# A change to a kernel

A Trainium2 kernel in raw Bass. Each change is traced through the code before it is run; then its result is given, and at the end why.

## The inputs

From the reference program:

~~~python
kernel_name = 'mk_macaron_d2_jaxref_r8_04b47e'
~~~

The reference program's inputs, by name, type and shape:

~~~text
L0_attn_x: float32 [8, 1024, 128]
L0_attn_W_in: float32 [128, 512]
L0_attn_conv_w: float32 [256, 1, 4]
L0_attn_W_x: float32 [256, 32]
L0_attn_W_dt: float32 [16, 256]
L0_attn_b_dt: float32 [256]
L0_attn_W_Bp: float32 [16, 256]
L0_attn_D_param: float32 [256]
L0_attn_W_out: float32 [256, 128]
L0_ffn_ln_w: float32 [128]
L0_ffn_Wg: float32 [128, 8]
L0_ffn_bg: float32 [8]
L0_ffn_W1a: float32 [8, 128, 512]
L0_ffn_b1a: float32 [8, 512]
L0_ffn_W1b: float32 [8, 128, 512]
L0_ffn_b1b: float32 [8, 512]
L0_ffn_W2: float32 [8, 512, 128]
L0_ffn_b2: float32 [8, 128]
L1_attn_in_proj_w: float32 [512, 128]
L1_attn_conv_w: float32 [256, 1, 4]
L1_attn_conv_b: float32 [256]
L1_attn_x_proj_w: float32 [192, 64]
L1_attn_dt_proj_w: float32 [256, 16]
L1_attn_dt_proj_b: float32 [256]
L1_attn_A_log: float32 [256, 16]
L1_attn_Dskip: float32 [256]
L1_attn_out_proj_w: float32 [128, 256]
L1_ffn_router_w: float32 [8, 128]
L1_ffn_w1: float32 [8, 128, 512]
L1_ffn_w2: float32 [8, 512, 128]
~~~

## The kernel

This version passes the check below. Parts that the changes do not touch are left out, as marked.

~~~python
import numpy as np
import concourse.bass as bass
from concourse import mybir
from contextlib import ExitStack, contextmanager
F32 = mybir.dt.float32
BF16 = mybir.dt.bfloat16
I32 = mybir.dt.int32
ALU = mybir.AluOpType
ACT = mybir.ActivationFunctionType
AX = mybir.AxisListType
P = 128
D = 128
SEQS = 8
SEQ = 1024
TOK = SEQS * SEQ
NT = TOK // P
E = 8
F = 512
FC = F // P
BLK = 256
NBLK = (2 * TOK + E * (BLK - 1)) // BLK
ROWS = NBLK * BLK
# ... lines 23 to 25 left out
RMS_EPS = float(np.finfo(np.float32).eps)
GRP = 4
EARLY = 3
NG = NT // GRP
# ... lines 30 to 36 left out
def two_slot_loop(eng, n, step):
    step(0, 0)
    step(1, 1)
    with eng.Fori(0, (n - 2) // 2) as i:
        step(i * 2 + 2, 0)
        step(i * 2 + 3, 1)
def slots_loop(eng, n, slots, step):
    for t in range(slots):
        step(t, t)
    with eng.Fori(1, n // slots) as i:
        for t in range(slots):
            step(i * slots + t, t)
def at(t, size=1):
    return slice(t * size, (t + 1) * size) if isinstance(t, int) else bass.ds(t * size, size)
# ... lines 51 to 54 left out
    def link(ins):
        count[0] += 1
        ins.then_inc(sem, 1)
        eng.wait_ge(sem, count[0])
    return link
@contextmanager
def layer_semaphores(nc):
    before = nc.snapshot_sems()
    yield
    nc.all_engine_barrier()
    nc.clear_and_free_semaphores(nc.allocated_since(before))
    nc.all_engine_barrier()
def load_and_constants(nc, c, x_dram):
    with ExitStack() as ctx:
        c.x_loaded = [nc.alloc_semaphore(f"x_loaded{q}") for q in range(NG // 2)]
        pool_step = nc.alloc_semaphore("const_pool_step")
# ... lines 71 to 77 stand in the diff
        beyond_i = ctx.enter_context(nc.sbuf_tensor("beyond_i", [P, ROWS // P], I32))
        block = ctx.enter_context(nc.Block())
        x_v = x_dram.rearrange("b s d -> (b s) d").rearrange("(j p) d -> p j d", p=P)
        @block.sync
        def _(sp):
            for q in range(NG // 2):
                sp.dma_start(c.x[:, at(q, 2 * GRP), :], x_v[:, at(q, 2 * GRP), :]).then_inc(c.x_loaded[q], 16)
        @block.gpsimd
        def _(pool):
            link = chain(pool, pool_step)
            link(nc.gpsimd.memset(c.ident[:, :], 0.0))
            link(nc.gpsimd.affine_select(out=c.ident[:, :], in_=c.ident[:, :], compare_op=ALU.not_equal,
                                         fill=1.0, base=0, pattern=[[-1, P]], channel_multiplier=1))
            link(nc.gpsimd.memset(c.earlier[:, :], 0.0))
            link(nc.gpsimd.affine_select(out=c.earlier[:, :], in_=c.earlier[:, :], compare_op=ALU.is_gt,
                                         fill=-1.0, base=0, pattern=[[1, P]], channel_multiplier=-1))
            link(nc.gpsimd.memset(c.ones_bf[:, :], 1.0))
            link(nc.gpsimd.memset(c.ones_f[:, :], 1.0))
            link(nc.gpsimd.memset(c.restart[:, :, :], 1.0))
# ... lines 97 to 103 stand in the diff
            link(nc.gpsimd.iota(beyond_i[:, :], pattern=[[P, ROWS // P]], base=2 * TOK, channel_multiplier=1))
        @block.vector
        def _(dve):
            dve.wait_ge(pool_step, 15)
            nc.vector.tensor_copy(c.expert_id[:, :, :], iota_i[:, :, :])
            nc.vector.tensor_copy(c.row_code[:, :], row_i[:, :])
            nc.vector.tensor_copy(c.block_row[:, :], blk_i[:, :])
            nc.vector.tensor_copy(c.low[:, :, :], low_i[:, :, :])
            nc.vector.tensor_copy(c.high[:, :, :], high_i[:, :, :])
            nc.vector.tensor_copy(c.tile_code[:, :, :, :], tile_i[:, :, :, :])
            nc.vector.tensor_copy(c.beyond[:, :], beyond_i[:, :])
def moe(nc, c, tag, gated, w, rows_before=False, by_token=False, cuts=(), add=0, pace=2, out=None):
    PACK = 3 * F + 2 * FC + D if gated else 2 * F
    W1A, W1B, B1A, B1B = 0, F, 2 * F, 2 * F + FC
    W2 = 2 * F + 2 * FC if gated else F
    B2 = W2 + F
    ends = tuple(cuts) + (NT,)
    S = len(ends)
    with ExitStack() as ctx:
        def sb(name, shape, dt=F32):
            return ctx.enter_context(nc.sbuf_tensor(f"{tag}_{name}", shape, dt))
# ... lines 125 to 127 left out
        gate_w = sb("gate_w", [D, E])
        weight, get_i = c.weight, c.get_i
        source = sb("source", [P, ROWS // P], I32)
        block_pack = sb("block_pack", [P, NBLK + 2], I32)
        w_loaded = sem("w_loaded")
        gate_loaded = sem("gate_loaded")
        if by_token:
            target = sb("target", [P, ROWS // P], I32)
        if gated:
            ln_w = sb("ln_w", [P, 1])
            gate_b = sb("gate_b", [P, E])
        packs_3d = packs[:, :, :]
        def loads(sp):
            for name, off, width in w["up"] + [(v, W2 + k * D, D) for k, v in enumerate(w["down"])]:
                sp.dma_start(packs_3d[:, :, off:off + width], name).then_inc(w_loaded, 16)
            if gated:
# ... lines 144 to 146 left out
                sp.dma_start(packs_3d[:, :, B2:B2 + D], w["b2"].rearrange("(a e) d -> a e d", a=1).to_broadcast([P, E, D])).then_inc(w_loaded, 16)
        DEEP = 8
        with ExitStack() as rc:
            def rsb(name, shape, dt=F32):
                return rc.enter_context(nc.sbuf_tensor(f"{tag}_{name}", shape, dt))
# ... lines 152 to 157 left out
            if not gated:
# ... lines 159 to 162 left out
            pos_i = rsb("pos_i", [P, 2, NT], I32)
            low_i = rsb("low_i", [P, 2, NT], I32)
            high_i = rsb("high_i", [P, 2, NT], I32)
            low = rsb("low", [P, NG, 2, GRP], BF16)
            high = rsb("high", [P, NG, 2, GRP], BF16)
# ... lines 168 to 171 left out
            xcT = rsb("xcT", [D, 2, GRP * P])
            L = rsb("L", [P, NT, E])
            oh = [rsb(f"oh{k}", [P, NT, E]) for k in range(2)]
            t8 = rsb("t8", [P, NT, E])
            u8 = rsb("u8", [P, NT, E])
            chosen = rsb("chosen", [P, NT, E], BF16)
            m = [rsb(f"m{k}", [P, NT]) for k in range(2)]
            place = rsb("place", [P, NT, E])
            shifted = [rsb(f"shifted{i}", [P, E, NT]) for i in range(2)] if S > 1 else None
            over = rsb("over", [P, E, NT])
            ind = rsb("ind", [P, NT])
            rank = rsb("rank", [P, NT])
            keep = rsb("keep", [P, NT])
            cum = rsb("cum", [P, E, NT])
            upto = rsb("upto", [P, S, E])
            upto_i = rsb("upto_i", [P, S, E], I32)
            size = rsb("size", [P, S, E])
# ... lines 189 to 203 stand in the diff
            dve_step = rsem("route_dve_step")
            transposed = rsem("transposed")
            copied = rsem("copied")
            logits_done = rsem("logits_done")
            logits_shifted = rsem("logits_shifted")
            exp_done = rsem("exp_done")
            chosen_ready = rsem("chosen_ready")
            counted = rsem("counted")
            xs_ready = rsem("xs_ready")
            xs_stored = [rsem(f"xs_stored{u}") for u in range(DEEP)]
            stat_done, moments_done, spread_ready = rsem("stat_done"), rsem("moments_done"), rsem("spread_ready")
            root_ready, scale_step, scales_ready = rsem("root_ready"), rsem("scale_step"), rsem("scales_ready")
            self_added = rsem("self_added")
            rows_here = [rsem(f"rows_here{u}") for u in range(4)]
            rows_added = rsem("rows_added")
# ... lines 219 to 224 stand in the diff
            block = rc.enter_context(nc.Block())
            @block.vector
            def _(dve):
                link = chain(dve, dve_step)
                gain, guard = (1.0 + RMS_EPS, RMS_EPS * LN_EPS) if gated else (1.0, LN_EPS)
                def add_rows(g):
                    dve.wait_ge(rows_here[g % 4], (g // 4 + 1) * 32)
                    for k in range(2):
                        if k == 1:
                            dve.wait_ge(rows_added, g * 2 * GRP + GRP)
                        for j in range(GRP):
                            t = g * GRP + j
                            nc.vector.scalar_tensor_tensor(
                                out=c.x[:, at(t), :], in0=got[:, g % 4, k, j, :].unsqueeze(1), scalar=weight[k][:, at(t)],
# ... lines 239 to 252 left out
                    nc.vector.tensor_scalar(spread[:, cols], moments[:, cols, 1], gain, guard, ALU.mult, ALU.add).then_inc(spread_ready, 1)
                def scales(n):
                    cols = at(n, 2 * GRP)
                    dve.wait_ge(root_ready, n + 1)
                    nc.vector.reciprocal(rstd[:, cols], spread[:, cols]).then_inc(scale_step, 1)
                    dve.wait_ge(scale_step, n * 2 + 1)
                    nc.vector.scalar_tensor_tensor(out=shift[:, cols], in0=moments[:, cols, 0], scalar=-1.0, in1=rstd[:, cols],
                                                   op0=ALU.mult, op1=ALU.mult).then_inc(scales_ready, 1)
                    if not gated:
                        nc.vector.tensor_scalar(own_gain[:, cols], rstd[:, cols], 0.5, 1.0, ALU.mult, ALU.add).then_inc(scales_ready, 1)
# ... lines 263 to 307 stand in the diff
                    dve.wait_ge(exp_done, 1)
                    link(nc.vector.tensor_scalar(keep[:, :], rank[:, :], 1.0, None, ALU.add))
                    link(nc.vector.reciprocal(keep[:, :], keep[:, :]))
                    link(nc.vector.tensor_scalar(weight[0][:, :], keep[:, :], 0.5, None, ALU.mult))
                    link(nc.vector.tensor_tensor(weight[1][:, :], weight[0][:, :], rank[:, :], ALU.mult))
                else:
                    link(nc.vector.tensor_tensor(ind[:, :], m[0][:, :], m[1][:, :], ALU.add))
                    link(nc.vector.reciprocal(keep[:, :], ind[:, :]))
                    for k in range(2):
                        link(nc.vector.scalar_tensor_tensor(out=weight[k][:, :], in0=m[k][:, :], scalar=0.5,
                                                            in1=keep[:, :], op0=ALU.mult, op1=ALU.mult))
                dve.wait_ge(counted, 1)
                link(nc.vector.tensor_tensor_scan(cum[:, :, :].rearrange("p e t -> p (e t)"), c.restart[:, :, :].rearrange("p e t -> p (e t)"),
                                                  tot_ps[:, :], 0.0, ALU.mult, ALU.add))
                for i, end in enumerate(ends):
                    if gated:
                        link(nc.vector.tensor_scalar(upto_i[:, i, :], cum[:, :, end - 1], float(BLK - 1), None, ALU.add))
                    else:
                        link(nc.vector.tensor_scalar(upto_i[:, i, :], cum[:, :, end - 1], float(CAP), float(BLK - 1), ALU.min, ALU.add))
                link(nc.vector.tensor_tensor(cum[:, :, :], cum[:, :, :], by_expert[0], ALU.add))
                link(nc.vector.tensor_scalar(upto_i[:, :, :], upto_i[:, :, :], BLK.bit_length() - 1, BLK.bit_length() - 1,
# ... lines 329 to 331 left out
                if S > 1:
                    link(nc.vector.tensor_tensor(size[:, 1:S, :], upto[:, 1:S, :], upto[:, 0:S - 1, :], ALU.subtract))
                link(nc.vector.tensor_tensor_scan(run_end[:, :, :].rearrange("p i e -> p (i e)"), c.ones_f[:, 0:S * E],
                                                  size[:, :, :].rearrange("p i e -> p (i e)"), 0.0, ALU.mult, ALU.add))
                link(nc.vector.tensor_tensor(offset[:, :, :], run_end[:, :, :], upto[:, :, :], ALU.subtract))
                if S > 1:
                    link(nc.vector.tensor_tensor(further[:, 1:S, :], offset[:, 1:S, :], offset[:, 0:S - 1, :], ALU.subtract))
                def over_tiles(v):
                    return v.unsqueeze(2).to_broadcast([P, E, NT])
                if not gated:
                    link(nc.vector.tensor_scalar(over[:, :, :], cum[:, :, :], float(CAP), DROPPED, ALU.is_ge, ALU.mult))
                    link(nc.vector.tensor_tensor(cum[:, :, :], cum[:, :, :], over[:, :, :], ALU.add))
                for i in range(1, S):
                    link(nc.vector.tensor_tensor(over[:, :, :], cum[:, :, :], over_tiles(upto[:, i - 1, :]), ALU.is_ge))
# ... lines 346 to 348 left out
                if S > 1:
                    link(nc.vector.tensor_tensor(cum[:, :, :], cum[:, :, :], shifted[(S - 1) % 2][:, :, :], ALU.add))
                link(nc.vector.tensor_tensor(place[:, :, :], cum[:, :, :].rearrange("p e t -> p t e"),
                                             offset[:, 0, :].unsqueeze(1).to_broadcast([P, NT, E]), ALU.add))
                for k in range(2):
                    link(nc.vector.tensor_tensor(t8[:, :, :], oh[k][:, :, :], place[:, :, :], ALU.mult))
                    link(nc.vector.tensor_reduce(pos[:, k, :], t8[:, :, :], AX.X, ALU.add))
                link(nc.vector.tensor_copy(pos_i[:, :, :], pos[:, :, :]))
                if not by_token:
                    for k in range(2):
                        link(nc.vector.scalar_tensor_tensor(out=get_i[k][:, :], in0=pos[:, k, :], scalar=DROPPED,
                                                            in1=pos[:, k, :], op0=ALU.is_lt, op1=ALU.mult))
                link(nc.vector.tensor_scalar(high_i[:, :, :], pos_i[:, :, :], P.bit_length() - 1, None, ALU.logical_shift_right))
                link(nc.vector.tensor_scalar(low_i[:, :, :], pos_i[:, :, :], P - 1, None, ALU.bitwise_and))
                link(nc.vector.tensor_copy(high[:, :, :, :], high_i[:, :, :].rearrange("p k (g j) -> p g k j", j=GRP)))
                link(nc.vector.tensor_copy(low[:, :, :, :], low_i[:, :, :].rearrange("p k (g j) -> p g k j", j=GRP)))
                for g in range(NG):
                    wait(dve, marks_used, g - 1)
                    nc.vector.tensor_tensor(is_high[:, g % 2, :, :, :], c.high[:, :, :].unsqueeze(1).to_broadcast([P, GRP, ROWS // P, 2]),
                                            over_columns(high[:, g, :, :], ROWS // P), ALU.is_equal).then_inc(high_ready, 1)
                    nc.vector.tensor_tensor(is_low[:, g % 2, :, :, :], c.low[:, :, :].unsqueeze(1).to_broadcast([P, GRP, P, 2]),
                                            over_columns(low[:, g, :, :], P), ALU.is_equal).then_inc(low_ready, 1)
                    dve.wait_ge(high_ready, g + 1)
                    nc.vector.tensor_tensor(coded[:, g % 2, 0, :, :, :], is_high[:, g % 2, :, :, :],
                                            over_columns(c.tile_code[:, g, :, :], ROWS // P), ALU.mult).then_inc(tiles_coded, 1)
                if not gated:
# ... lines 375 to 388 stand in the diff
                link(nc.vector.tensor_tensor(value, value, src_ps[:, 1, :], ALU.add))
# ... lines 390 to 395 stand in the diff
                    link(nc.vector.tensor_tensor(target[:, :], code, padding, ALU.add))
            @block.tensor
            def _(pe):
                pe.wait_ge(gate_loaded, 48 if gated else 16)
                def turn(g):
                    pe.wait_ge(xs_ready, g * GRP + GRP)
                    wait(pe, copied, g - 1)
                    for k in range(GRP):
                        ins = nc.tensor.transpose(tps[g % 2][:, at(k, P)], xs[:, g % DEEP, k, :], c.ident[:, :])
                    ins.then_inc(transposed, 1)
# ... lines 406 to 412 stand in the diff
                for g in range(NG):
                    if g + 1 < NG:
                        turn(g + 1)
                    logits(g)
                pe.wait_ge(chosen_ready, 1)
                ch = chosen[:, :, :].rearrange("p t e -> p e t")
                nc.tensor.matmul(by_expert[0], c.earlier[:, :], ch, start=True, stop=True)
                nc.tensor.matmul(by_expert[1], c.ones_bf[:, :], ch, start=True, stop=True).then_inc(counted, 1)
                for g in range(NG):
                    pe.wait_ge(low_ready, g + 1)
                    pe.wait_ge(tiles_coded, g + 1)
                    pe.wait_ge(rows_coded, g + 1)
                    for j in range(2 * GRP):
# ... lines 426 to 431 stand in the diff
                    act.wait_ge(spread_ready, n + 1)
                    cols = at(n, 2 * GRP)
                    nc.scalar.activation(spread[:, cols], spread[:, cols], ACT.Sqrt).then_inc(root_ready, 1)
                def normalise(g):
                    act.wait_ge(scales_ready, (g // 2 + 1) * (1 if gated else 3))
                    wait(act, transposed, g - DEEP + 1)
                    wait(act, xs_stored[g % DEEP], g // DEEP * 16)
                    for j in range(GRP):
                        t = g * GRP + j
                        nc.scalar.activation(xs[:, g % DEEP, j:j + 1, :], c.x[:, at(t), :], ACT.Identity,
                                             scale=rstd[:, at(t)], bias=shift[:, at(t)]).then_inc(xs_ready, 1)
                def copy_out(g):
                    act.wait_ge(transposed, g + 1)
                    wait(act, logits_done, g - 1)
                    if gated:
# ... lines 447 to 465 stand in the diff
                                         scale=c.row_code[:, 0:1]).then_inc(rows_coded, 1)
            @block.gpsimd
            def _(pool):
                if not gated:
                    for t in range(NT):
                        pool.wait_ge(scales_ready, (t // (2 * GRP) + 1) * 3)
                        pool.wait_ge(xs_ready, t + 1)
                        nc.gpsimd.tensor_scalar(c.x[:, at(t), :], c.x[:, at(t), :], own_gain[:, at(t)], own_shift[:, at(t)],
                                                ALU.mult, ALU.add).then_inc(self_added, 1)
            @block.sync
            def _(sp):
# ... lines 477 to 484 left out
                def gate_loads():
                    sp.dma_start(gate_w[:, :], w["gate"], allow_slow_non_contiguous=True).then_inc(gate_loaded, 16)
                    if gated:
                        sp.dma_start(ln_w[:, :], w["ln_w"].rearrange("(d a) -> d a", a=1), allow_slow_non_contiguous=True).then_inc(gate_loaded, 16)
                        sp.dma_start(gate_b[:, :], w["gate_b"].rearrange("(a d) -> a d", a=1).to_broadcast([P, E])).then_inc(gate_loaded, 16)
                gate_loads()
                for g in range(NG):
                    if rows_before:
# ... lines 493 to 495 left out
                        if g + 3 < NG:
# ... lines 497 to 499 left out
                for u in range(DEEP):
                    sp.wait_ge(xs_stored[u], NG // DEEP * 16)
        with ExitStack() as rc:
            def rsb(name, shape, dt=F32):
                return rc.enter_context(nc.sbuf_tensor(f"{tag}_{name}", shape, dt))
            def bank(name):
                return rc.enter_context(nc.psum_tensor(f"{tag}_{name}", [P, 2, BLK], F32))
            def rsem(name):
                return nc.alloc_semaphore(f"{tag}_{name}")
            AHEAD = 4
            rows = rsb("rows", [P, AHEAD, 2, D])
            rowsT = rsb("rowsT", [D, 2, BLK])
            own = rsb("own", [P, 2, W2 + F])
            own_b2 = rsb("own_b2", [P, 2, D]) if gated else None
            bias_ready = rsem("bias_ready")
            act_a = rsb("act_a", [P, 2, 2, BLK])
            hid = rsb("hid", [P, 2, FC, BLK])
# ... lines 517 to 520 left out
            B_ps = [bank(f"B_ps{h}") for h in range(2)] if gated else None
            Y_ps = [rc.enter_context(nc.psum_tensor(f"{tag}_Y_ps{u}", [P, 2, D], F32)) for u in range(2)]
            rows_loaded = [rsem(f"rows_loaded{u}") for u in range(AHEAD)]
            rows_used = rsem("rows_used")
            rowsT_ready = rsem("rowsT_ready")
            up_ready = rsem("up_ready")
            down_ready = rsem("down_ready")
            a_ready = rsem("a_ready")
            b_ready = rsem("b_ready")
            silu_ready = rsem("silu_ready")
            hid_ready = rsem("hid_ready")
            y_ready = rsem("y_ready")
            y_copied = rsem("y_copied")
            y_stored = [rsem(f"y_stored{u}") for u in range(AHEAD)]
            block = rc.enter_context(nc.Block())
# ... lines 536 to 539 left out
            full_at = [min((2 * P * end + E * (BLK - 1)) // BLK, NBLK) for end in ends]
            turn_of, turns = {b: [] for b in range(NBLK)}, 0
            for b in range(NBLK):
                for _ in range(pace):
                    part = next((i for i, end in enumerate(ends) if turns < 2 * end))
                    if turns < 2 * add and b >= full_at[part] + LEAD:
# ... lines 546 to 548 left out
            if add:
                mine = rsb("mine", [P, RINGS, 2, D])
                mine_here = [rsem(f"mine_here{u}") for u in range(RINGS)]
                mine_added, x_stored = rsem("mine_added"), rsem("x_stored")
                o_v = None if out is None else out.rearrange("b s d -> (b s) d").rearrange("(t p) d -> p t d", p=P)
            def get_row(pool, t, k):
                part = next(i for i, end in enumerate(ends) if t < end)
                if k == 0 and (t == 0 or t in ends):
                    for u in range(AHEAD):
                        pool.wait_ge(y_stored[u], rounds(full_at[part], u) * 16)
                wait(pool, mine_added, (t - RINGS) * 2 + k + 1)
                pool.indirect_dma_start(mine[:, t % RINGS, k, :], None, c.rows_out[0:full_at[part] * BLK, :],
                                        bass.IndirectOffsetOnAxis(get_i[k][:, t:t + 1], 0)).then_inc(mine_here[t % RINGS], 16)
            def add_row(dve, t, k):
# ... lines 563 to 565 left out
                nc.vector.scalar_tensor_tensor(
                    out=c.x[:, at(t), :], in0=mine[:, t % RINGS, k, :].unsqueeze(1), scalar=weight[k][:, at(t)],
# ... lines 568 to 573 left out
            def all_blocks(eng, step):
                for b in range(AHEAD + 2):
                    step(b, b % 2, b % AHEAD, b // AHEAD, first=(b == 0))
                with eng.Fori(0, (NBLK - 3) // AHEAD - 1) as i:
                    for j in range(AHEAD + 2, 2 * AHEAD + 2):
                        step(i * AHEAD + j, j % 2, j % AHEAD, i + j // AHEAD)
                step(NBLK - 1, 0, (NBLK - 1) % AHEAD, (NBLK - 1) // AHEAD, last=True)
# ... lines 581 to 584 left out
            assert (NBLK - 3) % AHEAD == 0
            @block.gpsimd
            def _(pool):
# ... lines 588 to 600 left out
                for b in range(NBLK):
# ... lines 602 to 608 left out
                if by_token:
                    for b in range(NBLK - LAG, NBLK):
                        scatter(b)
                    for u in range(AHEAD):
                        pool.wait_ge(y_stored[u], rounds(NBLK, u) * 32)
            @block.tensor
            def _(pe):
                def turn(b, u, used):
                    pe.wait_ge(rows_loaded[u], used * 32 + 32)
                    wait(pe, rowsT_ready, b)
                    for r in range(2):
                        ins = nc.tensor.transpose(T_ps[:, r, 0:P], rows[:, u, r, :], c.ident[:, :])
                    ins.then_inc(rows_used, 1)
                def up(b, slot, h):
# ... lines 623 to 627 left out
                    if gated:
# ... lines 629 to 643 left out
                def step(b, slot, u, used, first=False, last=False):
# ... lines 645 to 654 left out
                all_blocks(pe, step)
                down(NBLK - 1, 0)
            @block.scalar
            def _(act):
                def turned(b, slot):
                    act.wait_ge(rows_used, b + 1)
                    wait(act, a_ready if not gated else b_ready, b * 2 - 2)
                    turned_rows = rowsT[:, slot, :].rearrange("p (r q) -> p r q", r=2)
                    if gated:
# ... lines 664 to 666 left out
                def silu(b, slot, h):
                    act.wait_ge(a_ready, b * 2 + h + 1)
                    if gated:
# ... lines 670 to 678 left out
                def step(b, slot, last=False):
# ... lines 680 to 685 left out
                step(0, 0)
                step(1, 1)
                with act.Fori(0, (NBLK - 3) // 2) as i:
                    step(i * 2 + 2, 0)
                    step(i * 2 + 3, 1)
                step(NBLK - 1, 0, last=True)
            @block.vector
            def _(dve):
                def expert_of(b):
                    return dve.value_load(block_pack[0:1, at(b)], min_val=0, max_val=E - 1)
                def select_up(b, slot, e):
                    wait(dve, b_ready if gated else a_ready, b * 2 - 2)
                    if gated:
# ... lines 699 to 717 left out
                def finish(b, slot, u, used):
                    dve.wait_ge(y_ready, b + 1)
                    wait(dve, y_stored[u], used * (32 if by_token else 16))
                    if gated:
                        dve.wait_ge(bias_ready, b + 1)
                        nc.vector.tensor_tensor(y_sb[:, u, :, :], Y_ps[slot][:, :, :],
                                                own_b2[:, slot, :].unsqueeze(1).to_broadcast([P, 2, D]),
# ... lines 725 to 727 left out
                def step(b, slot, u, used, first=False, last=False):
# ... lines 729 to 731 left out
                    if gated:
# ... lines 733 to 735 left out
                    if gated:
                        mul(b, slot, 1)
                    if not last:
                        select_down(b + 1, 1 - slot, e)
                        if gated:
# ... lines 741 to 745 left out
                if gated:
                    select_bias(0, 0, e0)
                if not add:
                    all_blocks(dve, step)
                else:
                    for b in range(NBLK):
                        step(b, b % 2, b % AHEAD, b // AHEAD, first=(b == 0), last=(b == NBLK - 1))
                        for t, k in turn_of[b - LAG_ADD] if b >= LAG_ADD else ():
                            add_row(dve, t, k)
                finish(NBLK - 1, 0, (NBLK - 1) % AHEAD, (NBLK - 1) // AHEAD)
                for b in range(NBLK - LAG_ADD, NBLK):
# ... lines 757 to 761 left out
            def _(sp):
# ... lines 763 to 765 left out
                if not by_token:
                    if out is None:
                        all_blocks(sp, store)
                    else:
                        sent = 0
                        for b in range(NBLK):
# ... lines 772 to 776 left out
                        for g in range(sent, NG):
                            send_x(sp, g)
                        sp.wait_ge(x_stored, NG * 16)
                    for u in range(AHEAD):
                        sp.wait_ge(y_stored[u], rounds(NBLK, u) * 16)
def gated_scan(nc, c, tag, w):
# ... lines 783 to 789 left out
    with ExitStack() as ctx:
        def sb(name, shape, dt=F32):
            return ctx.enter_context(nc.sbuf_tensor(f"{tag}_{name}", shape, dt))
# ... lines 793 to 821 left out
        banks = [ctx.enter_context(nc.psum_tensor(f"{tag}_bank{i}", [P, 512], F32)) for i in range(BANKS)]
# ... lines 823 to 857 left out
        block = ctx.enter_context(nc.Block())
        @block.sync
        def _(sp):
# ... lines 861 to 863 left out
            load(tap_rows[:, :, :], w["taps"].rearrange("(a k) i -> a k i", a=1).to_broadcast([P, CONV, INNER]))
# ... lines 865 to 907 left out
        def _(pe):
# ... lines 909 to 944 left out
            def turn_rows(t):
                for g in range(2):
# ... lines 947 to 949 left out
                    for k in range(GRP):
                        ins = nc.tensor.transpose(use.ps[:, at(k, P)], xn[:, g * GRP + k, :], c.ident[:, :])
# ... lines 952 to 961 left out
            def project_wide(t, part):
                for cc in range(HC):
                    Use("low", t, cc).taken(pe)
                for k in range(part * HALVES * HC, (part + 1) * HALVES * HC):
# ... lines 966 to 984 left out
        def _(act):
            act.wait_ge(loaded, LOADS)
            act.wait_ge(cleared, 5)
            def keep_of(s):
                for k in (HALVES * HC - 2, HALVES * HC - 1):
                    Use("wide", s, k).taken(act)
                nc.scalar.activation(keep[:, :, :], keep[:, :, :], ACT.Exp).then_inc(exp_ready, 1)
# ... lines 992 to 1073 left out
        def _(dve):
# ... lines 1075 to 1095 left out
            def convolve(t):
                for i, m in enumerate(ON_DVE):
# ... lines 1098 to 1101 left out
                    for step in range(CONV - 1):
                        k = CONV - 2 - step
                        wait(dve, conv_step, done + step)
# ... lines 1105 to 1107 left out
            def scan(s):
# ... lines 1109 to 1111 left out
                nc.vector.tensor_scalar(keep[:, :, :], keep[:, :, :], 0.0, float(np.float32(1) - np.float32(1e-4)),
# ... lines 1113 to 1159 left out
def selective_scan(nc, c, tag, w):
# ... lines 1161 to 1167 left out
    with ExitStack() as ctx:
        def sb(name, shape, dt=F32):
            return ctx.enter_context(nc.sbuf_tensor(f"{tag}_{name}", shape, dt))
        def sem(name):
            return nc.alloc_semaphore(f"{tag}_{name}")
        def ps(name, width):
            return ctx.enter_context(nc.psum_tensor(f"{tag}_{name}", [P, width], F32))
# ... lines 1175 to 1187 left out
        index = sb("index", [P, 2, TILES], I32)
# ... lines 1189 to 1250 left out
        def windows(step, slot, step_last=False):
            for s in range(-1, SEQS + 1):
                for i in range(ALLN):
                    if 0 <= s < SEQS and not step_last:
                        step(s * ALLN + i)
                    slot(s, s + 1 if s + 1 < SEQS else None, i)
                    if 0 <= s < SEQS and step_last:
                        step(s * ALLN + i)
# ... lines 1259 to 1261 left out
        block = ctx.enter_context(nc.Block())
        @block.sync
        def _(sp):
# ... lines 1265 to 1269 left out
            load(taps, w["taps"].rearrange("(a k) i -> a k i", a=1).to_broadcast([P, CONV, INNER]))
# ... lines 1271 to 1280 left out
            def load_B(q):
# ... lines 1282 to 1285 left out
                sp.dma_start(B_row[q % RING][:, :],
                             bc_rows[q // ALLN % 2, h, 0, :, n, :].unsqueeze(0).to_broadcast([P // 2, 2, SEQ])
                             ).then_inc(B_loaded[q % RING], 16)
            def load_C(q):
# ... lines 1290 to 1293 left out
                sp.dma_start(C_row[q % RING][:, :],
                             bc_rows[q // ALLN % 2, h, 1, :, n, :].unsqueeze(0).to_broadcast([P // 2, 2, SEQ])
                             ).then_inc(C_loaded[q % RING], 16)
            def step(q):
# ... lines 1298 to 1317 left out
            windows(step, slot)
        @block.gpsimd
        def _(pool):
# ... lines 1321 to 1341 left out
            def soften(t, h, i):
                done = t * 4 * HALVES + 4 * h
                if i == 0:
                    pool.wait_ge(soft_act, t * 8 + 4 * h + 4)
                    nc.gpsimd.tensor_tensor(e[:, h, :], e[:, h, :], e1[:, h, :], ALU.subtract).then_inc(soft_pool, 1)
# ... lines 1347 to 1367 left out
            def step(q):
# ... lines 1369 to 1387 left out
            windows(step, slot)
        @block.tensor
        def _(pe):
            def reduce(q):
# ... lines 1392 to 1395 left out
                for cc in range(HC):
                    ins = nc.tensor.matmul(y_ps[:, at(cc, 512)], c.ident[:, :], prod[q % 2][:, at(cc, 512)],
# ... lines 1398 to 1403 left out
            def project_out(s, g, part):
                use = Use("out", s, g)
                if part == 0:
                    pe.wait_ge(y_gated, s * HALVES + HALVES)
                    use.fill(pe)
                for j in range(2 * part, 2 * part + 2):
# ... lines 1410 to 1412 left out
                if part == 1:
# ... lines 1414 to 1419 left out
            def turn_rows(t, g):
# ... lines 1421 to 1423 left out
                for k in range(GRP):
                    ins = nc.tensor.transpose(use.ps[:, at(k, P)], xn[:, g * GRP + k, :], c.ident[:, :])
                ins.then_inc(use.full, 1)
            def convolve(t, k, part):
                use = Use("conv", t, k)
                m, cc = k // HC, k % HC
                if part == 0:
# ... lines 1431 to 1433 left out
                for tap in range(2 * part, 2 * part + 2):
                    ins = nc.tensor.matmul(use.ps[:, :], w_conv[:, tap, at(m, P)], xnT[:, cc * 512 + tap:cc * 512 + tap + 512],
                                           start=(tap == 0), stop=(tap == CONV - 1))
                if part == 1:
# ... lines 1438 to 1454 left out
            def slot(s, t, i):
                if s >= 1 and 1 <= i < 3:
                    for part in range(2):
                        project_out(s - 1, i - 1, part)
# ... lines 1459 to 1480 left out
        def _(act):
            def decay_of(q):
# ... lines 1483 to 1487 left out
                nc.scalar.activation(dA[q % 2][:, :], delta[s % 2][:, h, :], ACT.Exp,
# ... lines 1489 to 1547 left out
            def exponent(t, h):
                act.wait_ge(abs_done, t * 4 + h * 2 + 2)
                nc.scalar.activation(e[:, h, :], e[:, h, :], ACT.Exp, scale=-1.0).then_inc(soft_act, 1)
# ... lines 1551 to 1559 left out
            def step(q):
# ... lines 1561 to 1600 left out
            nc.scalar.activation(decay[:, :, :], decay[:, :, :], ACT.Exp).then_inc(decay_ready, 1)
# ... lines 1602 to 1604 left out
            windows(step, slot)
        @block.vector
        def _(dve):
# ... lines 1608 to 1641 left out
            def step(q):
# ... lines 1643 to 1674 left out
            for h in range(HALVES):
                nc.vector.tensor_scalar(skip[:, h, :], c.ident[:, :], d_skip[:, h:h + 1], None, ALU.mult).then_inc(skip_ready, 1)
            windows(step, slot)
def program(nc, a, out, stages=range(6)):
    with ExitStack() as ctx:
        def sb(name, shape, dt=F32):
            return ctx.enter_context(nc.sbuf_tensor(name, shape, dt))
        c = Core()
        c.x = sb("x_res", [P, NT, D])
        c.ident = sb("ident", [P, P])
        c.earlier = sb("earlier", [P, P], BF16)
        c.ones_bf = sb("ones_bf", [P, P], BF16)
        c.ones_f = sb("ones_f", [P, NT])
        c.restart = sb("restart", [P, E, NT])
        c.weight = [sb(f"weight{k}", [P, NT]) for k in range(2)]
# ... lines 1690 to 1696 stand in the diff
        c.beyond = sb("beyond", [P, ROWS // P])
        c.rows_in = nc.dram_tensor("rows_in", [TOK, D], F32, kind="Internal").ap()
        c.rows_out = nc.dram_tensor("rows_out", [ROWS, D], F32, kind="Internal").ap()
        c.rows_by_token = nc.dram_tensor("rows_by_token", [2 * TOK, D], F32, kind="Internal").ap()
        c.rows_by_choice = [c.rows_by_token[at(k, TOK), :] for k in range(2)]
        load_and_constants(nc, c, a["L0_attn_x"])
        def moe0(tag):
            w = {"gate": a["L0_ffn_Wg"], "gate_b": a["L0_ffn_bg"], "ln_w": a["L0_ffn_ln_w"],
                 "up": [(a["L0_ffn_W1a"].rearrange("e d f -> d e f"), 0, F),
                        (a["L0_ffn_W1b"].rearrange("e d f -> d e f"), F, F)],
# ... lines 1707 to 1760 left out
~~~

## The check

Each version is built for the chip and then run in the instruction-level simulator with its race detector on. The run must end, and the outputs must be finite and agree with the reference within bounds. A version can fail by a data race, a semaphore race, a deadlock, NaN or inf, wrong values, a read of memory that it has not written, or a refusal by the build. The simulator fills memory that was never written with NaN and refuses most reads of bytes that still belong to an earlier tile.

## Change 1, to the kernel above

~~~diff
--- before.py
+++ after.py
@@ -71,7 +71,7 @@
         dve_step = nc.alloc_semaphore("const_dve_step")
         iota_i = ctx.enter_context(nc.sbuf_tensor("iota_i", [P, NT, E], I32))
         row_i = ctx.enter_context(nc.sbuf_tensor("row_i", [P, 1], I32))
-        blk_i = ctx.enter_context(nc.sbuf_tensor("blk_i", [P, NBLK + 2], I32))
+        blk_i = ctx.enter_context(nc.sbuf_tensor("blk_i", [P, 1], I32))
         low_i = ctx.enter_context(nc.sbuf_tensor("low_i", [P, P, 2], I32))
         high_i = ctx.enter_context(nc.sbuf_tensor("high_i", [P, ROWS // P, 2], I32))
         tile_i = ctx.enter_context(nc.sbuf_tensor("tile_i", [P, NG, 2, GRP], I32))
@@ -97,7 +97,7 @@
             link(nc.gpsimd.memset(c.restart[:, :, 0:1], 0.0))
             link(nc.gpsimd.iota(iota_i[:, :, :], pattern=[[0, NT], [1, E]], base=0, channel_multiplier=0))
             link(nc.gpsimd.iota(row_i[:, :], pattern=[[0, 1]], base=1, channel_multiplier=1))
-            link(nc.gpsimd.iota(blk_i[:, :], pattern=[[BLK, NBLK + 2]], base=0, channel_multiplier=0))
+            link(nc.gpsimd.iota(blk_i[:, :], pattern=[[0, 1]], base=0, channel_multiplier=BLK))
             link(nc.gpsimd.iota(low_i[:, :, :], pattern=[[1, P], [0, 2]], base=0, channel_multiplier=0))
             link(nc.gpsimd.iota(high_i[:, :, :], pattern=[[1, ROWS // P], [0, 2]], base=0, channel_multiplier=0))
             link(nc.gpsimd.iota(tile_i[:, :, :, :], pattern=[[GRP, NG], [NT, 2], [1, GRP]], base=0, channel_multiplier=0))
@@ -189,15 +189,16 @@
             run_end = rsb("run_end", [P, S, E])
             offset = rsb("offset", [P, S, E])
             further = rsb("further", [P, S, E])
-            bmap = rsb("bmap", [P, NBLK + 2])
-            passed = rsb("passed", [P, NBLK + 2, S * E])
-            round_done = rsb("round_done", [P, NBLK + 2])
+            passed = rsb("passed", [P, S * E])
+            bmap = rsb("bmap", [P, 1])
+            bmap_i = rsb("bmap_i", [P, 1], I32)
+            spread_map = rsb("spread_map", [P, P], BF16)
             tps = [rc.enter_context(nc.psum_tensor(f"{tag}_tps{u}", [P, GRP * P], F32)) for u in range(2)]
-            lps = rc.enter_context(nc.psum_tensor(f"{tag}_lps", [P, NT * E], F32))
+            lps = [rc.enter_context(nc.psum_tensor(f"{tag}_lps{part}", [P, NT * E], F32)) for part in range(2)]
             pre_ps = rc.enter_context(nc.psum_tensor(f"{tag}_pre", [P, NT * E], F32))
             tot_ps = rc.enter_context(nc.psum_tensor(f"{tag}_tot", [P, NT * E], F32))
             src_ps = rc.enter_context(nc.psum_tensor(f"{tag}_src", [P, 2, ROWS // P], F32))
-            lps3 = lps[:, :].rearrange("p (t e) -> p t e", e=E)
+            lps3 = [v[:, 0:NT * E // 2].rearrange("p (t e) -> p t e", e=E) for v in lps]
             by_expert = [v[:, :].rearrange("p (e t) -> p e t", e=E) for v in (pre_ps, tot_ps)]
             def rsem(name):
                 return nc.alloc_semaphore(f"{tag}_{name}")
@@ -219,6 +220,7 @@
             high_ready, low_ready, rows_coded = rsem("high_ready"), rsem("low_ready"), rsem("rows_coded")
             tiles_coded = rsem("tiles_coded")
             marks_used = rsem("marks_used")
+            map_ready, map_spread = rsem("map_ready"), rsem("map_spread")
             x_v = c.rows_in.rearrange("(t p) d -> p t d", p=P)
             def over_columns(v, n):
                 return v.rearrange("p k (j r) -> p (k j) r", r=2).unsqueeze(2).to_broadcast([P, GRP, n, 2])
@@ -263,45 +265,56 @@
                         nc.vector.scalar_tensor_tensor(out=own_shift[:, cols], in0=moments[:, cols, 0], scalar=-0.5, in1=rstd[:, cols],
                                                        op0=ALU.mult, op1=ALU.mult).then_inc(scales_ready, 1)
                     dve.sem_inc(scale_step, 1)
+                def over_experts(v):
+                    return v.unsqueeze(2).to_broadcast([P, NT // 2, E])
+                def softmax(part, step):
+                    ts = at(part, NT // 2)
+                    if step == 0:
+                        dve.wait_ge(logits_done, (part + 1) * NG // 2)
+                        link(nc.vector.tensor_copy(L[:, ts, :], lps3[part]))
+                        link(nc.vector.tensor_reduce(m[0][:, ts], L[:, ts, :], AX.X, ALU.max))
+                        nc.vector.tensor_tensor(t8[:, ts, :], L[:, ts, :], over_experts(m[0][:, ts]), ALU.subtract).then_inc(logits_shifted, 1)
+                    else:
+                        dve.wait_ge(exp_done, part + 1)
+                        link(nc.vector.tensor_reduce(ind[:, ts], u8[:, ts, :], AX.X, ALU.add))
+                        link(nc.vector.reciprocal(rank[:, ts], ind[:, ts]))
+                        link(nc.vector.tensor_tensor(L[:, ts, :], u8[:, ts, :], over_experts(rank[:, ts]), ALU.mult))
+                def best_two(part):
+                    ts = at(part, NT // 2)
+                    for k in range(2):
+                        link(nc.vector.tensor_reduce(m[k][:, ts], L[:, ts, :], AX.X, ALU.max))
+                        link(nc.vector.tensor_tensor(t8[:, ts, :], L[:, ts, :], over_experts(m[k][:, ts]), ALU.is_lt))
+                        link(nc.vector.scalar_tensor_tensor(out=t8[:, ts, :], in0=t8[:, ts, :], scalar=float(E),
+                                                            in1=c.expert_id[:, ts, :], op0=ALU.mult, op1=ALU.add))
+                        link(nc.vector.tensor_reduce(ind[:, ts], t8[:, ts, :], AX.X, ALU.min))
+                        link(nc.vector.tensor_tensor(oh[k][:, ts, :], c.expert_id[:, ts, :], over_experts(ind[:, ts]), ALU.is_equal))
+                        if k == 0:
+                            link(nc.vector.scalar_tensor_tensor(out=L[:, ts, :], in0=oh[0][:, ts, :], scalar=-3e38,
+                                                                in1=L[:, ts, :], op0=ALU.mult, op1=ALU.add))
                 for g in range(NG):
                     if rows_before:
                         add_rows(g)
                     if g % 2 == 0 and g > 0:
                         scales(g // 2 - 1)
+                    if g == NG - 2 and not gated:
+                        softmax(0, 0)
                     statistics(g)
                     if g % 2 == 1:
                         spreads(g // 2)
                 scales(NG // 2 - 1)
                 dve.wait_ge(gate_loaded, 48 if gated else 16)
+                for part in range(2):
+                    if gated:
+                        dve.wait_ge(logits_done, (part + 1) * NG // 2)
+                        link(nc.vector.tensor_tensor(L[:, at(part, NT // 2), :], lps3[part],
+                                                     gate_b[:, :].unsqueeze(1).to_broadcast([P, NT // 2, E]), ALU.add))
+                    else:
+                        if part == 1:
+                            softmax(1, 0)
+                        softmax(part, 1)
+                    best_two(part)
                 if not gated:
                     dve.wait_ge(self_added, NT)
-                dve.wait_ge(logits_done, NG)
-                if gated:
-                    link(nc.vector.tensor_tensor(L[:, :, :], lps3,
-                                                 gate_b[:, :].unsqueeze(1).to_broadcast([P, NT, E]), ALU.add))
-                else:
-                    link(nc.vector.tensor_copy(L[:, :, :], lps3))
-                    link(nc.vector.tensor_reduce(m[0][:, :], L[:, :, :], AX.X, ALU.max))
-                    nc.vector.tensor_tensor(t8[:, :, :], L[:, :, :],
-                                            m[0][:, :].unsqueeze(2).to_broadcast([P, NT, E]),
-                                            ALU.subtract).then_inc(logits_shifted, 1)
-                    dve.wait_ge(exp_done, 1)
-                    link(nc.vector.tensor_reduce(ind[:, :], u8[:, :, :], AX.X, ALU.add))
-                    link(nc.vector.reciprocal(rank[:, :], ind[:, :]))
-                    link(nc.vector.tensor_tensor(L[:, :, :], u8[:, :, :],
-                                                 rank[:, :].unsqueeze(2).to_broadcast([P, NT, E]), ALU.mult))
-                for k in range(2):
-                    bc = m[k][:, :].unsqueeze(2).to_broadcast([P, NT, E])
-                    link(nc.vector.tensor_reduce(m[k][:, :], L[:, :, :], AX.X, ALU.max))
-                    link(nc.vector.tensor_tensor(t8[:, :, :], L[:, :, :], bc, ALU.is_lt))
-                    link(nc.vector.scalar_tensor_tensor(out=t8[:, :, :], in0=t8[:, :, :], scalar=float(E),
-                                                        in1=c.expert_id[:, :, :], op0=ALU.mult, op1=ALU.add))
-                    link(nc.vector.tensor_reduce(ind[:, :], t8[:, :, :], AX.X, ALU.min))
-                    link(nc.vector.tensor_tensor(oh[k][:, :, :], c.expert_id[:, :, :],
-                                                 ind[:, :].unsqueeze(2).to_broadcast([P, NT, E]), ALU.is_equal))
-                    if k == 0:
-                        link(nc.vector.scalar_tensor_tensor(out=L[:, :, :], in0=oh[0][:, :, :], scalar=-3e38,
-                                                            in1=L[:, :, :], op0=ALU.mult, op1=ALU.add))
                 nc.vector.tensor_tensor(chosen[:, :, :], oh[0][:, :, :], oh[1][:, :, :], ALU.add).then_inc(chosen_ready, 1)
                 if gated:
                     nc.vector.tensor_tensor(ind[:, :], m[1][:, :], m[0][:, :], ALU.subtract).then_inc(logits_shifted, 1)
@@ -375,14 +388,12 @@
                     for k in range(2):
                         link(nc.vector.tensor_scalar(keep[:, :], pos[:, k, :], DROPPED, None, ALU.is_lt))
                         link(nc.vector.tensor_tensor(weight[k][:, :], weight[k][:, :], keep[:, :], ALU.mult))
-                link(nc.vector.tensor_tensor(passed[:, :, :], c.block_row[:, :].unsqueeze(2).to_broadcast([P, NBLK + 2, S * E]),
-                                             run_end[:, :, :].rearrange("p i e -> p (i e)").unsqueeze(1).to_broadcast([P, NBLK + 2, S * E]),
-                                             ALU.is_ge))
-                link(nc.vector.tensor_reduce(bmap[:, :], passed[:, :, :], AX.X, ALU.add))
-                for i in range(1, S):
-                    link(nc.vector.tensor_scalar(round_done[:, :], bmap[:, :], float(E), float(-E), ALU.is_ge, ALU.mult))
-                    link(nc.vector.tensor_tensor(bmap[:, :], bmap[:, :], round_done[:, :], ALU.add))
-                link(nc.vector.tensor_scalar(block_pack[:, :], bmap[:, :], float(E - 1), None, ALU.min))
+                link(nc.vector.tensor_scalar(passed[:, :], run_end[:, :, :].rearrange("p i e -> p (i e)"), c.block_row[:, 0:1], None, ALU.is_le))
+                link(nc.vector.tensor_reduce(bmap[:, :], passed[:, :], AX.X, ALU.add))
+                link(nc.vector.tensor_copy(bmap_i[:, :], bmap[:, :]))
+                link(nc.vector.tensor_scalar(bmap_i[:, :], bmap_i[:, :], E - 1, None, ALU.bitwise_and))
+                link(nc.vector.tensor_copy(bmap[:, :], bmap_i[:, :]))
+                nc.vector.tensor_scalar(spread_map[:, :], c.ident[:, :], bmap[:, 0:1], None, ALU.mult).then_inc(map_ready, 1)
                 dve.wait_ge(marks_used, NG)
                 value, code, second, padding = (found[:, i, :] for i in range(4))
                 link(nc.vector.tensor_scalar(value, src_ps[:, 0, :], float(P), None, ALU.mult))
@@ -390,6 +401,8 @@
                 link(nc.vector.tensor_scalar(code, value, -1.0, 0.0, ALU.add, ALU.max))
                 link(nc.vector.tensor_scalar(second, code, float(TOK), float(-TOK), ALU.is_ge, ALU.mult))
                 link(nc.vector.tensor_tensor(source[:, :], code, second, ALU.add))
+                dve.wait_ge(map_spread, 1)
+                link(nc.vector.tensor_copy(block_pack[:, :], tot_ps[:, 0:NBLK + 2]))
                 if by_token:
                     link(nc.vector.scalar_tensor_tensor(out=padding, in0=value, scalar=0.0, in1=c.beyond[:, :],
                                                         op0=ALU.is_equal, op1=ALU.mult))
@@ -406,7 +419,7 @@
                 def logits(g):
                     pe.wait_ge(copied, g + 1)
                     for k in range(GRP):
-                        ins = nc.tensor.matmul(lps[:, at(g * GRP + k, E)], xcT[:, g % 2, at(k, P)], gate_w[:, :],
+                        ins = nc.tensor.matmul(lps[g * 2 // NG][:, at(g * GRP % (NT // 2) + k, E)], xcT[:, g % 2, at(k, P)], gate_w[:, :],
                                                start=True, stop=True)
                     ins.then_inc(logits_done, 1)
                 turn(0)
@@ -426,6 +439,8 @@
                         ins = nc.tensor.matmul(src_ps[:, :, :], is_low[:, g % 2, j // 2, :, j % 2], coded[:, g % 2, :, j // 2, :, j % 2],
                                                start=(g == 0 and j == 0), stop=(g == NG - 1 and j == 2 * GRP - 1))
                     ins.then_inc(marks_used, 1)
+                pe.wait_ge(map_ready, 1)
+                nc.tensor.matmul(tot_ps[:, 0:P], c.ones_bf[:, :], spread_map[:, :], start=True, stop=True).then_inc(map_spread, 1)
             @block.scalar
             def _(act):
                 def root(n):
@@ -447,19 +462,24 @@
                         nc.scalar.activation(xcT[:, g % 2, :], tps[g % 2][:, :], ACT.Copy, scale=ln_w[:, 0:1]).then_inc(copied, 1)
                     else:
                         nc.scalar.copy(xcT[:, g % 2, :], tps[g % 2][:, :]).then_inc(copied, 1)
+                def exponentials(part):
+                    act.wait_ge(logits_shifted, part + 1)
+                    nc.scalar.activation(u8[:, at(part, NT // 2), :], t8[:, at(part, NT // 2), :], ACT.Exp).then_inc(exp_done, 1)
                 act.wait_ge(gate_loaded, 48 if gated else 16)
                 for g in range(NG):
                     if g % 2 == 0:
                         root(g // 2)
+                    if g == NG - 2 and not gated:
+                        exponentials(0)
                     normalise(g)
                     if g > 0:
                         copy_out(g - 1)
                 copy_out(NG - 1)
-                act.wait_ge(logits_shifted, 1)
                 if gated:
+                    act.wait_ge(logits_shifted, 1)
                     nc.scalar.activation(rank[:, :], ind[:, :], ACT.Exp).then_inc(exp_done, 1)
                 else:
-                    nc.scalar.activation(u8[:, :, :], t8[:, :, :], ACT.Exp).then_inc(exp_done, 1)
+                    exponentials(1)
                 for g in range(NG):
                     act.wait_ge(high_ready, g + 1)
                     nc.scalar.activation(coded[:, g % 2, 1, :, :, :], is_high[:, g % 2, :, :, :], ACT.Copy,
@@ -1690,7 +1710,7 @@
         c.get_i = [sb(f"get{k}", [P, NT], I32) for k in range(2)]
         c.expert_id = sb("expert_id", [P, NT, E])
         c.row_code = sb("row_code", [P, 1])
-        c.block_row = sb("block_row", [P, NBLK + 2])
+        c.block_row = sb("block_row", [P, 1])
         c.low = sb("low", [P, P, 2], BF16)
         c.high = sb("high", [P, ROWS // P, 2], BF16)
         c.tile_code = sb("tile_code", [P, NG, 2, GRP], BF16)
~~~

### Trace

1. Hunks in order.
 - Constants: `blk_i` becomes [P, 1], and its iota becomes p*BLK.
 - Route tensors: `passed` is [P, S*E], `bmap` is [P, 1], and `bmap_i` and bf16 `spread_map` [P, P] are new. `round_done` goes. `lps` becomes two PSUM tensors with half views `lps3`.
 - New semaphores `map_ready` and `map_spread`.
 - DVE: `softmax` and `best_two` work on halves. `softmax(0, 0)` is moved to g = 14, and the `self_added` wait moves later.
 - Block map: one block per partition, masked with E-1, turned into a diagonal, spread by a matmul into `tot_ps`, then copied to `block_pack`.
 - PE: logits are written to `lps[g * 2 // NG]`, and one matmul is added at the tail.
 - ACT: `exponentials(part)` is added, with part 0 at g = 14.
 - `c.block_row` becomes [P, 1].

2. Numbers. TOK = 8192, NT = 64, NG = 16, NBLK = 18424 // 256 = 71, NBLK + 2 = 73, ROWS // P = 142, S*E = 8S.

3. Constants. Is `dve.wait_ge(pool_step, 15)` still right? There are two links each for ident and earlier, four memsets (ones_bf, ones_f and restart twice), and seven iotas: 15. The number of links is unchanged. `tensor_copy(c.block_row[:, :], blk_i[:, :])` is [P, 1] to [P, 1], and the iota form is that of `row_i`. Values reach 127*256 = 32512, exact in fp32.

4. PSUM space. `tps` takes 2 banks (512 fp32 each), `lps` 2, `pre` 1, `tot` 1, and `src` 284 fp32 = 1136 bytes, 1 bank. That is seven of eight. Every tensor before `src_ps` is exactly 2 KiB, so each keeps its own bank. The printed lines show no outer PSUM tensor in `moe`; lines 125 to 127 are left out.

5. Logits addressing. g = 0 goes to `lps[0]` tiles 0..3; g = 7 to tiles 28..31, columns up to 256. g = 8 gives 8*2//16 = 1 and 32 % 32 = 0, so `lps[1]` tile 0. g = 15 gives tiles 28..31. The view `v[:, 0:NT * E // 2]` covers 256 columns, 32 tiles. All columns read are written. Each matmul has `start=True, stop=True`, so clearing a bank's bits harms no open sum.

6. Does DVE read a bank that PE is writing? `softmax(0, 0)` waits `logits_done` for 1*16//2 = 8, which logits(7) provides through its last matmul. The Trainium skill states that MATMULs complete in program order, so bank `lps[0]` is finished. PE then writes `lps[1]`, another bank. Part 1 waits for 16. The gated branch uses the same counts. No bank is shared at the time.

7. Can DVE at g = 14 wait for ever? logits(7) follows turn(8) on PE, which needs `xs_ready` 36, hence normalise(8), hence `scales_ready` 15 from scales(4), issued at g = 10. It also needs copy_out(7), which ACT does at its g = 8. Moreover scales(6), just before at g = 14, waits `root_ready` 7; root(6) sits at ACT's g = 12, after copy_out(10). So copies 0..10 have already been issued, and the wait is met.

8. ACT at g = 14: root(7) needs `spread_ready` 8, from spreads(7) at DVE g = 15. DVE reaches it without `exp_done`, since step 0 waits only for logits. Then `exponentials(0)` waits `logits_shifted` 1, which DVE already raised. normalise(14) needs scales(7), which DVE issues after the loop and before `softmax(0, 1)`; scales(7) needs only root(7). DVE then waits `exp_done` 1, which ACT gives before normalise(14). `softmax(1, 0)` needs `logits_done` 16, all fed by scales(7); then `exponentials(1)` waits 2 and DVE waits `exp_done` 2. There is no cycle.

9. Reuse within halves. The subtract to `t8` is not linked; is its result or input overwritten too soon? The next writes to `t8`, `m[0]` and `L` of that half come after `dve.wait_ge(exp_done, part + 1)`, which follows ACT's wait on that subtract. ACT's read of `t8` is closed by the same wait. `u8` is written by ACT before its `exp_done`. Every other step in `best_two` is linked. Both halves of `oh`, `m` and `ind` are filled before `chosen`.
 In the gated branch `logits_shifted` is raised once and `exp_done` waited at 1, as ACT's moved wait expects.

10. The removed order: `dve.wait_ge(self_added, NT)` now follows the selection. Pool reads and writes `c.x` and reads `own_gain` and `own_shift`; `best_two` and `softmax` touch none of them. The wait still stands before the block ends, so later users remain ordered. The gate-load wait still precedes the gated read of `gate_b`; the early softmax does not read it.

11. Block map arithmetic. `is_le` of run_end against the partition's block row equals the old `block_row >= run_end`. The count lies in 0..8S. The old loop subtracted 8 up to S-1 times, i.e. took the remainder for counts below 8S; `bitwise_and` 7 gives the same. At exactly 8S (block past every run) the old value was 7 and the new is 0. Is that wrong? Such a block holds padding only, since every place lies below the last run_end, and 0 satisfies `min_val=0, max_val=E - 1`. No real row changes expert. The integer form with `None` is that of the `low_i` line; the copies to and from I32 are exact.

12. Spread. `spread_map` is diag(bmap), 0..7 exact in bf16. ones.T @ diag gives bmap[n] in every row; N = 128 fits the bank, and both operands are bf16 SBUF. The scalar `bmap[:, 0:1]` is fp32 and linked. `tot_ps[:, 0:NBLK + 2]` is 73 of the 128 columns written.

13. Is `tot_ps` free? Its printed reader, the scan, is linked long before `map_ready`, and PE waits `map_ready`. DVE's copy waits `map_spread`. Meanwhile DVE reads `src_ps`, another bank, after `marks_used` NG. PE's wait on `map_ready` follows its mark loop, while DVE raises `map_ready` after producing all marks: no cycle. The `block_pack` copy is linked, and `value_load` stands in the next block.

14. Weighing. The riskiest new accesses are the early read of `lps3[0]`, closed by `dve.wait_ge(logits_done, (part + 1) * NG // 2)` with the separate bank, and the reuse of `tot_ps`, closed by `map_ready` and `map_spread`. Left-out lines such as `statistics` remain unseen. No fault was found; the version is expected to pass.

Verdict before the run: it passes the check (chance of passing: 88 in 100).

### Result

The version passed the check. It also gave the right result on a Trainium2 chip.

## Why change 1 passed

A near version failed with a data race:

~~~text
PsumBankConflict: PSUM bank conflict (core 0): DVE READ(m0_lps) and the earlier PE WRITE(m0_lps) both use PSUM bank 2, partitions 0-31, and nothing orders them: the earlier instruction is PE instruction #108 and engine DVE is only synchronized with PE instructions through #96.
Prior Instruction I-694 :  PE Matmult out=[dt.float32@m0_lps_set+408:[[512, 128], [1, 8]]] in=[dt.float32@m0_gate_w_set:[[8, 128], [1, 8]], dt.float32@m0_xcT_set+384:[[1024, 128], [1, 128]]] start_tensor_calc=True stop_tensor_calc=True tile_size=(128, 128) tile_position=(0, 0)  update:S[m0_logits_done]++1
[cut]
~~~

From that version to this one:

~~~diff
--- before.py
+++ after.py
@@ -195,9 +195,9 @@
             spread_map = rsb("spread_map", [P, P], BF16)
             tps = [rc.enter_context(nc.psum_tensor(f"{tag}_tps{u}", [P, GRP * P], F32)) for u in range(2)]
-            lps = rc.enter_context(nc.psum_tensor(f"{tag}_lps", [P, NT * E], F32))
+            lps = [rc.enter_context(nc.psum_tensor(f"{tag}_lps{part}", [P, NT * E], F32)) for part in range(2)]
             pre_ps = rc.enter_context(nc.psum_tensor(f"{tag}_pre", [P, NT * E], F32))
             tot_ps = rc.enter_context(nc.psum_tensor(f"{tag}_tot", [P, NT * E], F32))
             src_ps = rc.enter_context(nc.psum_tensor(f"{tag}_src", [P, 2, ROWS // P], F32))
-            lps3 = lps[:, :].rearrange("p (t e) -> p t e", e=E)
+            lps3 = [v[:, 0:NT * E // 2].rearrange("p (t e) -> p t e", e=E) for v in lps]
             by_expert = [v[:, :].rearrange("p (e t) -> p e t", e=E) for v in (pre_ps, tot_ps)]
             def rsem(name):
@@ -272,5 +272,5 @@
                     if step == 0:
                         dve.wait_ge(logits_done, (part + 1) * NG // 2)
-                        link(nc.vector.tensor_copy(L[:, ts, :], lps3[:, ts, :]))
+                        link(nc.vector.tensor_copy(L[:, ts, :], lps3[part]))
                         link(nc.vector.tensor_reduce(m[0][:, ts], L[:, ts, :], AX.X, ALU.max))
                         nc.vector.tensor_tensor(t8[:, ts, :], L[:, ts, :], over_experts(m[0][:, ts]), ALU.subtract).then_inc(logits_shifted, 1)
@@ -307,5 +307,5 @@
                     if gated:
                         dve.wait_ge(logits_done, (part + 1) * NG // 2)
-                        link(nc.vector.tensor_tensor(L[:, at(part, NT // 2), :], lps3[:, at(part, NT // 2), :],
+                        link(nc.vector.tensor_tensor(L[:, at(part, NT // 2), :], lps3[part],
                                                      gate_b[:, :].unsqueeze(1).to_broadcast([P, NT // 2, E]), ALU.add))
                     else:
@@ -420,5 +420,5 @@
                     pe.wait_ge(copied, g + 1)
                     for k in range(GRP):
-                        ins = nc.tensor.matmul(lps[:, at(g * GRP + k, E)], xcT[:, g % 2, at(k, P)], gate_w[:, :],
+                        ins = nc.tensor.matmul(lps[g * 2 // NG][:, at(g * GRP % (NT // 2) + k, E)], xcT[:, g % 2, at(k, P)], gate_w[:, :],
                                                start=True, stop=True)
                     ins.then_inc(logits_done, 1)
~~~

The tightest place is DVE reading the first half of the logits while PE still writes the second half. It holds because of `lps = [... for part in range(2)]`. Each half is [P, NT * E] fp32, 512 columns, one full 2 KiB bank. The matmul writes `lps[g * 2 // NG]`, so groups 0 to 7 write one bank and 8 to 15 the other, 256 columns in each, while `lps3[part]` reads only its own. The wait for 8 therefore covers every write to the first bank.

The near version kept one `lps`. Its message names PE #108 writing at +408: 408 / 8 = tile 51, the last matmul of `logits(12)`. At 8 PE instructions a group after the first 4 transposes, that is 4 + 13 × 8 = 108. DVE was ordered only through #96, the end of `turn(12)`. m0 passes `gate_b` and `ln_w`, so the reader is likely the gated `tensor_tensor` that reads `lps3[:, at(part, NT // 2), :]` after a wait for 8. The columns are disjoint, but the bank is shared.

The deciding rule is a skill page's: PSUM must be guarded by bank × quadrant, not by address. The message applies the same rule.

The trace in hindsight. Steps 5 and 6 decided it: `g = 8 gives 8*2//16 = 1` and the wait for 8 that covers bank `lps[0]`. Recounted, xs_ready 36, scales_ready 15, the 15 constant links and NBLK 71 all stand. No step that decides the verdict is false. Step 11 overstates with "every place lies below the last run_end": in the ungated branch `over` adds DROPPED to the places at or past CAP, and those picks get weight zero through `keep`, so its conclusion stands. The result settles the deadlock doubts of steps 7 and 8, the block map of step 11 for this input, and the reuse of `tot_ps` in steps 12 and 13. Steps 4 and 13 leaned on left-out lines: an outer PSUM tensor in `moe`, and other readers of `tot_ps`.

To carry over. When a wait for a whole PSUM tensor is split so that one engine reads part of it while TensorE still writes the rest, check that the two parts lie in different banks, or at least in different quadrants; disjoint columns of one bank × quadrant are not enough.
